# A change to a kernel

A Trainium2 kernel in raw Bass for eight cores. Each change is traced through the code before it is run; then its result is given, and at the end why.

## The inputs

From the reference program:

~~~python
kernel_name = 'mk_seq_postln_d1_jaxref_4096_0b775b'
def setup_inputs(seed: int = 0):
    np.random.seed(seed)
    _w = jnp.asarray
    def _L0_attn_setup():
        import math
        import jax, jax.numpy as jnp
        import numpy as np
        NH, NKV, HD, THETA = (32, 8, 128, 500000.0)
        def rotate_half(x):
            x1, x2 = jnp.split(x, 2, axis=-1)
            return jnp.concatenate((-x2, x1), axis=-1)
        def rope_cos_sin(seq_len, dim, base, dtype):
            inv_freq = 1.0 / base ** (jnp.arange(0, dim, 2, dtype=jnp.float32) / dim)
            t = jnp.arange(seq_len, dtype=jnp.float32)
            freqs = jnp.outer(t, inv_freq)
            emb = jnp.concatenate((freqs, freqs), -1)
            return (jnp.cos(emb).astype(dtype), jnp.sin(emb).astype(dtype))
        def attention(x, wq, wk, wv, wo):
            B, S, H = x.shape
            n_rep = NH // NKV
            q = (x @ wq.T).reshape(B, S, NH, HD).transpose(0, 2, 1, 3)
            k = (x @ wk.T).reshape(B, S, NKV, HD).transpose(0, 2, 1, 3)
            v = (x @ wv.T).reshape(B, S, NKV, HD).transpose(0, 2, 1, 3)
            cos, sin = rope_cos_sin(S, HD, THETA, x.dtype)
            cos = cos[None, None]
            sin = sin[None, None]
            q = q * cos + rotate_half(q) * sin
            k = k * cos + rotate_half(k) * sin
            k = jnp.repeat(k, n_rep, axis=1)
            v = jnp.repeat(v, n_rep, axis=1)
            scores = jnp.einsum('bhqd,bhkd->bhqk', q, k) / math.sqrt(HD)
            causal = jnp.tril(jnp.ones((S, S), dtype=bool))
            scores = jnp.where(causal, scores, jnp.finfo(scores.dtype).min)
            probs = jax.nn.softmax(scores, axis=-1)
            out = jnp.einsum('bhqk,bhkd->bhqd', probs, v)
            out = out.transpose(0, 2, 1, 3).reshape(B, S, H)
            return out @ wo.T
        key = jax.random.key(seed)
        ks = jax.random.split(key, 5)
        B, S, H = (1, 2048, 4096)
        sc = 1.0 / math.sqrt(H)
        return {'x': jax.random.normal(ks[0], (B, S, H), jnp.float32), 'wq': jax.random.normal(ks[1], (H, H), jnp.float32) * sc, 'wk': jax.random.normal(ks[2], (NKV * HD, H), jnp.float32) * sc, 'wv': jax.random.normal(ks[3], (NKV * HD, H), jnp.float32) * sc, 'wo': jax.random.normal(ks[4], (H, H), jnp.float32) * sc}
    _L0_attn_in = _L0_attn_setup()
    def _L0_ffn_setup():
        import jax, jax.numpy as jnp
        import numpy as np
        key = jax.random.key(seed)
        k1, k2 = jax.random.split(key)
        B, S, D_IN, D_OUT = (4, 2048, 4096, 4096)
        input = jax.random.normal(k1, (B, S, D_IN), dtype=jnp.float32)
        bound = 1.0 / np.sqrt(D_IN)
        weight = jax.random.uniform(k2, (D_OUT, D_IN), dtype=jnp.float32, minval=-bound, maxval=bound)
        scale_param = jnp.ones((D_OUT,), dtype=jnp.float32)
        return {'input': input, 'weight': weight, 'scale_param': scale_param}
    _L0_ffn_in = _L0_ffn_setup()
    _d = {
        "L0_attn_x": _L0_attn_in["x"],
        "L0_attn_wq": _L0_attn_in["wq"],
        "L0_attn_wk": _L0_attn_in["wk"],
        "L0_attn_wv": _L0_attn_in["wv"],
        "L0_attn_wo": _L0_attn_in["wo"],
        "L0_ffn_weight": _L0_ffn_in["weight"],
        "L0_ffn_scale_param": _L0_ffn_in["scale_param"],
    }
    _x0 = _d["L0_attn_x"]
    _d["L0_attn_x"] = jax.random.normal(jax.random.fold_in(jax.random.key(seed), 1), (8, 2048, 4096), dtype=_x0.dtype)
    del _x0
    return _d
~~~

## The kernel

This version passes the check below. Parts that the changes do not touch are left out, as marked.

~~~python
import math
from contextlib import ExitStack
import numpy as np
import concourse.bass as bass
import concourse.mybir as mybir
from concourse.bass_utils import run_bass_kernel_spmd
F32 = mybir.dt.float32
BF16 = mybir.dt.bfloat16
FP8 = mybir.dt.float8e4
AF = mybir.ActivationFunctionType
ALU = mybir.AluOpType
AX = mybir.AxisListType
S, D = 2048, 4096
NH, NKV, HD = 32, 8, 128
GQ = NH // NKV
IC = D // 128
ISCALE = 1.0 / math.sqrt(HD)
NG = NH * 4
PAIRS0 = (0, 2, 6, 12)
N_PAIR = NH * 20
N_QT = 6
N_TILE = 288
def pair_of(p):
    h, i = divmod(p, 20)
    qc = max(q for q in range(4) if PAIRS0[q] <= i)
    return h, qc, 2 * (i - PAIRS0[qc])
def select_no(p):
    h, qc, j0 = pair_of(p)
    return 2 * (h * 4 + qc) + (j0 - 4 * qc) // 2 if j0 >= 4 * qc else None
def last_pair(gi):
    return (gi // 4) * 20 + PAIRS0[gi % 4] + 2 * (gi % 4) + 1
def first_pair(gi):
    return (gi // 4) * 20 + PAIRS0[gi % 4]
TILES = [(k, 0, c) for p in (0, 2) for k in "kvq" for c in (p, p + 1)]
SLOT_TILES = [()]
# ... lines 36 to 42 left out
N_PROJ = len(TILES)
ROPE_NO, VT_NO = {}, {}
# ... lines 45 to 49 left out
ROPE_Q = {(_x[1], _x[2]): ROPE_NO[_t] for _t, _x in enumerate(TILES) if _x[0] == "q"}
ROPE_K = {(_x[1], _x[2]): ROPE_NO[_t] for _t, _x in enumerate(TILES) if _x[0] == "k"}
STRIPS = [("k", 0), ("v", 0), ("q", 0)] + [TILES[t][:2] for t in range(12, N_PROJ, 4)]
def schedule():
    signed = 0
    steps, later = [("start", 0, 0, 32), ("start", 1, 0, 12), ("turn", 0), ("start", 1, 12, 32)], []
    tick, scored = 0, []
    later.append((4, ("turn", 1)))
    def flush():
        for x in sorted([x for x in later if x[0] <= tick], key=lambda x: x[0]):
            later.remove(x)
            steps.append(x[1])
            if x[1][0] == "den":
                later.append((tick + 1, ("norm", x[1][1])))
    def product():
        p = scored.pop(0)
        steps.append(("product", p))
        h, qc, j = pair_of(p)
        if j == 4 * qc + 2:
            later.append((tick + 1, ("out", h * 4 + qc)))
            later.append((tick + 2, ("den", h * 4 + qc)))
    for s in range(1, NH + 1):
        if s < NH:
            pieces = [("piece", t, q) for t in SLOT_TILES[s] for q in range(4)]
        else:
            pieces = [("early", u, c, min(c + 4, 30)) for c in range(0, 30, 4) for u in range(2)]
        pairs = range((s - 1) * 20, s * 20)
        n = max(len(pieces), len(pairs))
        i0 = 6 if s == 1 else 0
        for i in range(n):
            for p in pairs[max(i - i0, 0) * len(pairs) // (n - i0):max(i + 1 - i0, 0) * len(pairs) // (n - i0)]:
                steps.append(("score", p))
                if pair_of(p)[2] >= 4 * pair_of(p)[1]:
                    steps.append(("select", p))
                if p:
                    steps.append(("acc", p - 1))
                if len(scored) == 2:
                    product()
                scored.append(p)
            for x in pieces[i * len(pieces) // n:(i + 1) * len(pieces) // n]:
                steps.append(x)
                if x[0] == "piece" and x[2] == 3 and TILES[x[1]][0] == "v" and VT_NO[x[1]] % 2:
                    later.append((tick + 2, ("turn", VT_NO[x[1]] // 2)))
            j, i1 = divmod(i, 15)
            if j < (len(pieces) // 32 * 2 or s in (4, 8, 12, 16)):
                if i1 in (2, 9):
                    steps.append(("abs", signed + j, i1 // 9))
                elif i1 in (4, 11):
                    steps.append(("sign", signed + j, i1 // 11))
                elif i1 == 13:
                    steps.append(("scale", signed + j))
            tick += 1
            flush()
        signed += len(pieces) // 32 * 2 or s in (4, 8, 12, 16)
    steps.append(("acc", N_PAIR - 1))
    while scored:
        tick += 1
        product()
    while later:
        tick += 1
        flush()
    return steps
STEPS = schedule()
RING = {x: i for i, x in enumerate(x for x in STEPS if x[0] in ("score", "den", "turn", "scale"))}
N_RING = len(RING)
LATE = ([("w", k, w) for w in range(32) for k in (0, 1)] + [("w", k, w) for w in range(32) for k in (2, 3)]
        + [("f", k, w) for w in range(32) for k in (0, 1)] + [("f", k, w) for k in (2, 3, 4) for w in range(32)])
def tokens(stage, k):
    return (k * 512, 512) if stage == "w" or k < 3 else (768 + k * 256, 256)
TILE_NO = {x: u for u, x in enumerate(LATE)}
LATE_STRIPS = [(u, u + 1) for u in range(0, 192, 2)] + [(u, u) for u in range(192, N_TILE)]
STRIP_OF = {u: n for n, (a, b) in enumerate(LATE_STRIPS) for u in (a, b)}
NORMS = [("w", 0), ("w", 1), ("w", 2), ("w", 3), ("f", 0), ("f", 1), ("f", 2), ("f", 3), ("f", 4)]
LAST_OF = [TILE_NO[a, k, 31] for a, k in NORMS]
SUMS_AT = [x + 2 if i < 6 else x + 1 for i, x in enumerate(LAST_OF)]
def norm_items():
    queue, out = [], []
    for u in range(N_TILE):
        n = 1 if u < 192 and u % 8 or 224 <= u < 256 else 2
        out.append(queue[:n] if len(queue) else [])
        queue = queue[n:]
        for m, at in enumerate(SUMS_AT):
            if at == u:
                queue += [(m, w) for w in range(32)]
    queue += [(8, w) for w in range(32)]
    return out + [queue]
ITEMS = norm_items()
ITEM_NO = {x: i for i, x in enumerate(x for y in ITEMS for x in y)}
def build_nc():
    nc = bass.Bass("TRN2", target_bir_lowering=False, dynamic_dma_scratch_size=8192)
    dt = nc.dram_tensor
    i_xt = dt("xt", [IC, 128, S], F32, kind="ExternalInput").ap()
    i_wq = dt("wq_s", [NH, 128, D], F32, kind="ExternalInput").ap()
    i_wk = dt("wk_s", [NKV, 128, D], F32, kind="ExternalInput").ap()
    i_wv = dt("wv_s", [NKV, 128, D], F32, kind="ExternalInput").ap()
    i_wo = dt("wo_s", [IC, 128, D], F32, kind="ExternalInput").ap()
    i_wf = dt("wf_s", [IC, 128, D], F32, kind="ExternalInput").ap()
    i_sp = dt("sp", [128, IC], F32, kind="ExternalInput").ap()
    i_cos = dt("ropecos", [128, S], F32, kind="ExternalInput").ap()
    i_sin2 = dt("ropesin2", [128, S], F32, kind="ExternalInput").ap()
    i_eye = dt("eye128", [128, 128], F32, kind="ExternalInput").ap()
    o_out = dt("out", [IC, 128, S], F32, kind="ExternalOutput").ap()
    d_at = dt("attn_scr", [NH, 128, S], BF16, kind="Internal").ap()
    d_sg = dt("sgn_scr", [IC, 128, D], FP8, kind="Internal").ap()
    d_wo = dt("wo_scr", [IC, 128, D], BF16, kind="Internal").ap()
    d_xa = dt("xa_scr", [IC, 128, S], F32, kind="Internal").ap()
# ... lines 156 to 159 left out
    def sem(name):
        return en(nc.semaphore(name))
    def sems(name, n):
        return [en(nc.semaphore(f"{name}{j}")) for j in range(n)]
    l_const, l_rope, l_sp = sem("l_const"), sem("l_rope"), sem("l_sp")
    l_x, l_s0 = sems("l_x", 2 * IC), sems("l_s0_", 8)
    l_ws, l_wf, l_sgst, l_att = sems("l_ws", 2), sem("l_wf"), sem("l_sgst"), sems("l_att", 2)
    l_wo, l_wl, l_sg, l_out = sem("l_wo"), sems("l_wl", 3), sems("l_sg", 4), sem("l_out")
    l_ah, l_xn, l_xast = sems("l_ah", 10), sems("l_xn", 3), sems("l_xast", 3)
    l_xl, l_nst = sems("l_xl", 3), sems("l_nst", 3)
    g_sel, v_one, t_proj, v_mul, v_rope, a_vt = sem("g_sel"), sem("v_one"), sem("t_proj"), sem("v_mul"), sem("v_rope"), sem("a_vt")
    t_ring, a_ring, a_rcp = sem("t_ring"), sem("a_ring"), sem("a_rcp")
    t_pv, a_pv = sem("t_pv"), sem("a_pv")
    v_sum, v_acc, v_accb, g_att = sem("v_sum"), sem("v_acc"), sem("v_accb"), sem("g_att")
    v_abs, a_sgn, v_cs = sem("v_abs"), sem("a_sgn"), sem("v_cs")
    t_late, v_tf, v_xa, a_sq = sem("t_late"), sem("v_tf"), sem("v_xa"), sem("a_sq")
# ... lines 176 to 178 left out
    XT = sx.enter_context(nc.sbuf_tensor("xtb", [128, IC * S], BF16))
    WS = [sx.enter_context(nc.sbuf_tensor(f"ws{j}", [128, D], BF16)) for j in range(2)]
    sx.close()
    YF = en(nc.sbuf_tensor("yfb", [128, IC * 512], F32))
    en(nc.sbuf_tensor("yfpad", [128, IC * 512], F32))
    W8 = [en(nc.sbuf_tensor(f"sgb{j}", [128, D], FP8)) for j in range(4)]
    EYEB = en(nc.sbuf_tensor("eyeb", [128, 128], BF16))
    ONE128 = en(nc.sbuf_tensor("one128", [128, 128], BF16))
    ONE32 = en(nc.sbuf_tensor("one32", [128, 128], F32))
    CSC = en(nc.sbuf_tensor("csc", [128, IC], F32))
    SPC = en(nc.sbuf_tensor("spc", [128, IC], F32))
    sa = ExitStack()
    ea = sa.enter_context
    COS = ea(nc.sbuf_tensor("cosb", [128, S], F32))
    SIN2 = ea(nc.sbuf_tensor("sin2b", [128, S], F32))
    s0 = ExitStack()
    FIRST = [s0.enter_context(nc.sbuf_tensor(f"first{j}", [128, D], BF16)) for j in range(2)]
    s0.close()
    WF = ea(nc.sbuf_tensor("wf", [128, D // 2], BF16))
    SG = ea(nc.sbuf_tensor("sg", [128, D // 2], FP8))
    PB = [ea(nc.sbuf_tensor(f"pb{j}", [128, 1024], BF16)) for j in range(3)]
    PVS = [ea(nc.sbuf_tensor(f"pvs{j}", [128, 512], F32)) for j in range(2)]
    KT = [ea(nc.sbuf_tensor(f"kt{j}", [128, S], BF16)) for j in range(2)]
    VB = [ea(nc.sbuf_tensor(f"vb{j}", [128, S], BF16)) for j in range(2)]
    QT = [ea(nc.sbuf_tensor(f"qt{j}", [128, 512], BF16)) for j in range(N_QT)]
    ACC = ea(nc.sbuf_tensor("acc", [128, 512], F32))
    ACCB = [ea(nc.sbuf_tensor(f"accb{j}", [128, 512], BF16)) for j in range(2)]
    RDB = [ea(nc.sbuf_tensor(f"rdb{j}", [128, 512], F32)) for j in range(2)]
    ATTN = [ea(nc.sbuf_tensor(f"attn{j}", [128, 512], BF16)) for j in range(2)]
    TMP1 = ea(nc.sbuf_tensor("tmp1", [128, 512], F32))
    VTS = [ea(nc.sbuf_tensor(f"vts{j}", [128, 512], BF16)) for j in range(2)]
    ABSP = ea(nc.sbuf_tensor("absp", [128, 256], F32))
    sa.close()
    sl = ExitStack()
    el = sl.enter_context
    WS.append(el(nc.sbuf_tensor("ws2", [128, D], BF16)))
    XN = [el(nc.sbuf_tensor(f"xn{j}", [128, 512], F32)) for j in range(3)]
    XA = [el(nc.sbuf_tensor(f"xa{j}", [128, 512], F32)) for j in range(3)]
    SQ = [el(nc.sbuf_tensor(f"sq{j}", [128, 512], F32)) for j in range(2)]
    TF = [el(nc.sbuf_tensor(f"tf{j}", [128, 512], F32)) for j in range(2)]
    XL = [el(nc.sbuf_tensor(f"xl{j}", [128, 512], F32)) for j in range(3)]
    NY = [el(nc.sbuf_tensor(f"ny{j}", [128, 512], F32)) for j in range(3)]
    ACS = [el(nc.sbuf_tensor(f"acs{j}", [128, 512], F32)) for j in range(2)]
    ACQ = [el(nc.sbuf_tensor(f"acq{j}", [128, 512], F32)) for j in range(2)]
    MEAN = [el(nc.sbuf_tensor(f"mean{j}", [128, 512], F32)) for j in range(2)]
    RSTD = [el(nc.sbuf_tensor(f"rstd{j}", [128, 512], F32)) for j in range(2)]
    MSQ = el(nc.sbuf_tensor("msq", [128, 512], F32))
    YX = el(nc.sbuf_tensor("yx", [128, 4 * 512], F32))
    sl.close()
    HALF = [XT[:, p * IC * 1024:(p + 1) * IC * 1024] for p in range(2)]
    def rows(k, c, stage="w"):
        t0, nt = tokens(stage, k)
        c0 = c * 1024 + t0 % 1024
        return HALF[t0 // 1024][:, c0:c0 + nt]
    PJ = [en(nc.psum_tensor(f"pj{j}", [128, 512], F32)) for j in range(2)]
    SR = [en(nc.psum_tensor(f"sr{j}", [128, 1024], F32)) for j in range(2)]
    PV = [en(nc.psum_tensor(f"pv{j}", [128, 512], F32)) for j in range(2)]
    LATE_BANKS = [PJ[0][:], PJ[1][:], SR[0][:, 0:512], SR[0][:, 512:1024], SR[1][:, 0:512], SR[1][:, 512:1024]]
    START_BANKS = [SR[0][:, 0:512], SR[0][:, 512:1024], PJ[0][:], PJ[1][:], SR[1][:, 0:512], SR[1][:, 512:1024],
                   PV[0][:], PV[1][:], PJ[0][:], PJ[1][:], SR[0][:, 0:512], SR[0][:, 512:1024]]
    def proj_bank(t):
        return START_BANKS[t] if t < 12 else PJ[t % 2][:]
    def ring_bank(e):
        return SR[e % 2 if e else 1]
    def proj_evacuated(eng, t):
        if t in VT_NO:
            eng.wait_ge(a_vt, VT_NO[t] + 1)
        else:
            eng.wait_ge(v_rope, ROPE_NO[t] + 1)
    def strip(n):
        return WS[n % 3] if n < 64 else W8[(n + 2) % 4]
    def strip_landed(eng, n):
        if n < 64:
            eng.wait_ge(l_wl[n % 3], 16 * (n // 3 + 1))
        else:
            eng.wait_ge(l_sg[n % 4], 16 * (n // 4 - 15))
    def width(u):
        return tokens(*LATE[u][:2])[1]
    def sum_of(u):
        stage, k, w = LATE[u]
        if u < 192:
            return XA[u % 3][:]
        if k == 2:
            return YF[:, w * 512:w * 512 + 512]
        if k == 4:
            return YF[:, 6144 + w * 256:6400 + w * 256]
        return YX[:, w * 256:w * 256 + 256] if w < 8 else YF[:, (w - 8) * 256:(w - 7) * 256]
    def tile_stored(eng, u):
        eng.wait_ge(l_xast[u % 3], 16 * (u // 3 + 1))
    def item_stored(eng, n):
        eng.wait_ge(l_nst[n % 3], 16 * (n // 3 + 1))
    def exponentials_ready(eng, p):
        if select_no(p) is None:
            eng.wait_ge(a_ring, RING["score", p] + 1)
        else:
            eng.wait_ge(g_sel, select_no(p) + 1)
    def tensor_program(t):
        t.wait_ge(v_one, 2)
        t.wait_ge(l_const, 16)
        def start(p, c0, c1):
            for c in range(c0, c1):
                if p == 0 and c % 4 == 0:
                    t.wait_ge(l_s0[c // 4], 48)
                t.wait_ge(l_x[p * IC + c], 16)
                for i in range(6):
                    tile = p * 6 + i
# ... lines 285 to 289 left out
                    if c == IC - 1:
                        mm.then_inc(t_proj, 1)
        def piece(tile, q):
            n, ch = tile // 4, TILES[tile][2]
            if q == 0:
                t.wait_ge(l_ws[n % 2], 16 * ((n - 1) // 2))
                proj_evacuated(t, tile - 2 if tile >= 14 else tile - 4)
            for c in range(q * 8, q * 8 + 8):
                mm = t.matmul(proj_bank(tile), WS[n % 2][:, c * 128:(c + 1) * 128], rows(ch, c),
                              start=(c == 0), stop=(c == IC - 1))
            if q == 3:
                mm.then_inc(t_proj, 1)
        def ring_free(e):
            if e == 0:
                t.wait_ge(v_rope, 4)
            elif e == 1:
                t.wait_ge(a_ring, 1)
            elif e == 2:
                t.wait_ge(v_rope, 8)
            else:
                t.wait_ge(a_ring, e - 1)
        def score(p):
            h, qc, j0 = pair_of(p)
            e = RING["score", p]
# ... lines 314 to 317 left out
            for j in (j0, j0 + 1):
                c0 = max(0, j - 4 * qc) * 128
                po = (j % 2) * 512
                mm = t.matmul(ring_bank(e)[:, po + c0:po + 512], kt[:, j * 128:(j + 1) * 128],
                              QT[gi % N_QT][:, c0:512], start=True, stop=True)
            mm.then_inc(t_ring, 1)
        def product(p):
            h, qc, j0 = pair_of(p)
            gi, vb = h * 4 + qc, VB[(h // GQ) % 2]
            exponentials_ready(t, p)
            if j0 == 0:
                t.wait_ge(a_ring, RING["turn", (h // GQ) * 2 + qc // 2] + 1)
                if gi >= 2:
                    t.wait_ge(a_pv, gi - 1)
                else:
                    t.wait_ge(v_rope, 5 + gi)
            for j in (j0, j0 + 1):
                c0 = max(0, j - 4 * qc) * 128
                po = (j % 2) * 512
                mm = t.matmul(PV[gi % 2][:, c0:512], vb[:, j * 128:(j + 1) * 128], PB[p % 3][:, po + c0:po + 512],
                              start=(j == 0), stop=(j == 4 * qc + 3))
            if j0 == 4 * qc + 2:
                mm.then_inc(t_pv, 1)
        def den(gi):
            e = RING["den", gi]
            ring_free(e)
            t.wait_ge(v_accb, gi + 1)
            t.matmul(ring_bank(e)[:, 0:512], ONE128[:], ACCB[gi % 2][:], start=True, stop=True).then_inc(t_ring, 1)
        def turn(k):
            e = RING["turn", k]
            ring_free(e)
            t.wait_ge(a_vt, 2 * k + 2)
            for b in range(8):
                mm = t.matmul(ring_bank(e)[:, b * 128:(b + 1) * 128], VTS[b // 4][:, b % 4 * 128:b % 4 * 128 + 128],
                              EYEB[:], start=True, stop=True)
            mm.then_inc(t_ring, 1)
        def scale(w):
            e = RING["scale", w]
            ring_free(e)
            t.wait_ge(v_abs, 2 * w + 2)
            t.matmul(ring_bank(e)[:, 0:1], ABSP[:, 0:128], ONE32[:, 0:1], start=True, stop=False)
            t.matmul(ring_bank(e)[:, 0:1], ABSP[:, 128:256], ONE32[:, 0:1], start=False,
                     stop=True).then_inc(t_ring, 1)
        def late(u, c0, c1):
            stage, k, w = LATE[u]
            n = STRIP_OF[u]
            if c0 == 0:
                strip_landed(t, n)
                if u < 2:
                    proj_evacuated(t, N_PROJ - 2 + u)
                elif u < 6:
                    t.wait_ge(a_ring, N_RING)
                elif u < 134:
                    t.wait_ge(v_xa, u - 5)
                else:
                    t.wait_ge(v_tf, u - 5 - 128)
                if stage == "f" and w == 0:
                    t.wait_ge(a_y1, ITEM_NO[min(k, 3), 31] + 1)
            for c in range(c0, c1):
                if stage == "w" and w == 0:
                    if c % 8 == 0:
                        t.wait_ge(l_ah[k // 2 * 5 + c // 8], 16)
                    elif c == 30:
                        t.wait_ge(l_ah[k // 2 * 5 + 4], 16)
                    elif c == 31:
                        t.wait_ge(g_att, NG - 3 + k)
                mm = t.matmul(LATE_BANKS[u % 6][:, 0:width(u)], strip(n)[:, c * 128:(c + 1) * 128], rows(k, c, stage),
                              start=(c == 0), stop=(c == IC - 1))
            if c1 == IC:
                mm.then_inc(t_late, 1)
        def sums(m):
            k = NORMS[m][1] % 2
            t.wait_ge(v_acs, LAST_OF[m] + 1)
            t.wait_ge(v_acq, LAST_OF[m] + 1)
            if m == 0:
                t.wait_ge(a_pv, NG)
            else:
                t.wait_ge(v_mv, 4 * m)
            n = tokens(*NORMS[m])[1]
            t.matmul(PV[0][:, 0:n], ONE32[:], ACS[k][:, 0:n], start=True, stop=True)
            t.matmul(PV[1][:, 0:n], ONE32[:], ACQ[k][:, 0:n], start=True, stop=True).then_inc(t_stat, 1)
        for x in STEPS:
            if x[0] == "start":
# ... lines 401 to 405 left out
            elif x[0] == "product":
                product(x[1])
            elif x[0] == "den":
                den(x[1])
            elif x[0] == "turn":
                turn(x[1])
            elif x[0] == "scale":
                scale(x[1])
            elif x[0] == "early":
                late(*x[1:])
        for u in range(N_TILE):
            late(u, 30 if u < 2 else 0, IC)
            for m in range(9):
                if SUMS_AT[m] == u:
                    sums(m)
        sums(8)
    def vector_program(v):
        v.memset(ONE128[:], 1.0).then_inc(v_one, 1)
        v.memset(ONE32[:], 1.0).then_inc(v_one, 1)
        v.wait_ge(l_rope, 32)
        def rope(tile):
# ... lines 427 to 430 left out
            else:
                dst = QT[(i * 4 + ch) % N_QT][:]
            v.wait_ge(t_proj, tile + 1)
            if r >= 1:
                v.wait_ge(v_rope, r)
# ... lines 436 to 440 left out
            if kind == "k" and i >= 2:
                v.wait_ge(t_ring, RING["score", last_pair((4 * i - 5) * 4 + 3)] + 1)
            if kind == "q" and i * 4 + ch >= N_QT:
                v.wait_ge(t_ring, RING["score", last_pair(i * 4 + ch - N_QT)] + 1)
            v.tensor_add(dst, TMP1[:], psum).then_inc(v_rope, 1)
        n_sum = 0
        def accumulate(p):
            nonlocal n_sum
            h, qc, j0 = pair_of(p)
            gi, pb = h * 4 + qc, PB[p % 3]
            c0, c1 = max(0, j0 - 4 * qc) * 128, max(0, j0 + 1 - 4 * qc) * 128
            exponentials_ready(v, p)
            if n_sum:
                v.wait_ge(v_sum, n_sum)
            if gi >= 1 and j0 == 0:
                v.wait_ge(v_accb, gi)
            if j0 == 0 and qc > 0:
                v.tensor_add(ACC[:], pb[:, 0:512], pb[:, 512:1024]).then_inc(v_acc, 1)
            else:
                if j0 == 0:
                    v.tensor_copy(ACC[:], pb[:, 0:512]).then_inc(v_sum, 1)
                else:
                    v.wait_ge(v_acc, p)
                    v.tensor_add(ACC[:, c0:512], ACC[:, c0:512], pb[:, c0:512]).then_inc(v_sum, 1)
                n_sum += 1
                v.wait_ge(v_sum, n_sum)
                v.tensor_add(ACC[:, c1:512], ACC[:, c1:512], pb[:, 512 + c1:1024]).then_inc(v_acc, 1)
            if j0 == 4 * qc + 2:
                v.wait_ge(v_acc, p + 1)
                if gi >= 2:
                    v.wait_ge(t_ring, RING["den", gi - 2] + 1)
                v.tensor_copy(ACCB[gi % 2][:], ACC[:]).then_inc(v_accb, 1)
        def absolute(w, half):
            v.wait_ge(l_wf, 16 * (2 * w + half + 1))
            if w >= 1:
                v.wait_ge(t_ring, RING["scale", w - 1] + 1)
            v.tensor_reduce(ABSP[:, half * 128:(half + 1) * 128], WF[:].rearrange("p (c o) -> p o c", c=16),
                            AX.X, ALU.add, apply_absolute_value=True).then_inc(v_abs, 1)
        for x in STEPS:
            if x[0] == "start" and x[3] == IC:
                for tile in (0, 1, 4, 5):
                    rope(x[1] * 6 + tile)
            elif x[0] == "piece" and x[2] == 3 and x[1] in ROPE_NO:
                rope(x[1])
            elif x[0] == "acc":
                accumulate(x[1])
            elif x[0] == "abs":
                absolute(x[1], x[2])
        v.wait_ge(a_ring, N_RING)
        v.wait_ge(l_sp, 16)
        v.tensor_scalar(CSC[:], CSC[:], 1.0 / D, 1e-8, op0=ALU.mult, op1=ALU.max).then_inc(v_cs, 1)
        v.wait_ge(v_cs, 1)
        v.tensor_tensor(CSC[:], CSC[:], SPC[:], op=ALU.mult).then_inc(v_cs, 1)
        v.wait_ge(v_cs, 2)
        v.wait_ge(g_att, NG)
        for j in range(2):
            v.wait_ge(l_att[j], 16 * (NG - 4) // 2)
        v.wait_ge(a_rcp, NG)
        v.wait_ge(l_sgst, 32 * IC)
        def evacuate(u):
            stage, k, w = LATE[u]
            nt = width(u)
            v.wait_ge(t_late, u + 1)
            if stage == "f":
                if u >= 130:
                    v.wait_ge(v_xa, u - 1)
                v.tensor_scalar(TF[u % 2][:, 0:nt], LATE_BANKS[u % 6][:, 0:nt], CSC[:, w:w + 1], 1.0e6,
                                op0=ALU.mult, op1=ALU.min).then_inc(v_tf, 1)
            v.wait_ge(l_xn[u % 3], 16 * (u // 3 + 1))
            if 3 <= u < 192:
                tile_stored(v, u - 3)
                v.wait_ge(a_sq, u - 2)
                v.wait_ge(v_acs, u - 2)
            if (stage, k) == ("f", 3) and w >= 8:
                v.wait_ge(v_ny, ITEM_NO[6, (w - 8) // 2] + 1)
            if (stage, k) == ("f", 4):
                v.wait_ge(v_ny, ITEM_NO[6, 12 + w // 2] + 1)
            if stage == "f":
                v.wait_ge(v_tf, u + 1 - 128)
                v.scalar_tensor_tensor(sum_of(u), TF[u % 2][:, 0:nt], -1.0e6, XN[u % 3][:, 0:nt],
                                       op0=ALU.max, op1=ALU.add).then_inc(v_xa, 1)
            else:
                v.tensor_add(XA[u % 3][:], LATE_BANKS[u % 6], XN[u % 3][:]).then_inc(v_xa, 1)
        def norm_before(u):
            stage, k, w = LATE[u]
            i = NORMS.index((stage, k))
            return i - 2 if w == 0 and i >= 2 else None
# ... lines 528 to 547 left out
        def moments(m):
# ... lines 549 to 554 left out
            v.tensor_scalar_mul(mean, PV[0][:, 0:nt], 1.0 / D).then_inc(v_mv, 1)
            v.tensor_scalar(rstd, PV[1][:, 0:nt], 1.0 / D, 1.0e-5, op0=ALU.mult, op1=ALU.add).then_inc(v_mv, 1)
            v.wait_ge(v_mv, 4 * m + 2)
            v.tensor_tensor(MSQ[:, 0:nt], mean, mean, op=ALU.mult).then_inc(v_mv, 1)
# ... lines 559 to 603 left out
    def scalar_program(s):
        def value_tile(tile):
            k = VT_NO[tile]
            s.wait_ge(t_proj, tile + 1)
            if k >= 2:
                s.wait_ge(t_ring, RING["turn", k // 2 - 1] + 1)
            s.copy(VTS[k % 2][:], proj_bank(tile)).then_inc(a_vt, 1)
        def exponential(p):
            h, qc, j0 = pair_of(p)
            e = RING["score", p]
            ps, pb = ring_bank(e), PB[p % 3]
            s.wait_ge(t_ring, e + 1)
            if p >= 3:
                s.wait_ge(v_acc, p - 2)
            if j0 >= 4 * qc:
                c0, c1 = (j0 - 4 * qc) * 128, (j0 + 1 - 4 * qc) * 128
                s.activation(pb[:, c0:512], ps[:, c0:512], AF.Exp, scale=ISCALE)
                s.activation(pb[:, 512 + c1:1024], ps[:, 512 + c1:1024], AF.Exp,
                             scale=ISCALE).then_inc(a_ring, 1)
            else:
                s.activation(pb[:], ps[:], AF.Exp, scale=ISCALE).then_inc(a_ring, 1)
        def output(gi):
            s.wait_ge(t_pv, gi + 1)
            if gi >= 2:
                s.wait_ge(g_att, gi - 1)
            s.copy(PVS[gi % 2][:], PV[gi % 2][:]).then_inc(a_pv, 1)
        def reciprocal(gi):
            e = RING["den", gi]
            s.wait_ge(t_ring, e + 1)
            if gi >= 2:
                s.wait_ge(g_att, gi - 1)
            s.activation(RDB[gi % 2][:], ring_bank(e)[:, 0:512], AF.Ln).then_inc(a_ring, 1)
            s.wait_ge(a_ring, e + 1)
            s.activation(RDB[gi % 2][:], RDB[gi % 2][:], AF.Exp, scale=-1.0).then_inc(a_rcp, 1)
        def turned(k):
            e, g, c0 = RING["turn", k], k // 2, k % 2 * 1024
            s.wait_ge(t_ring, e + 1)
            s.copy(VB[g % 2][:, c0:c0 + 1024], ring_bank(e)[:]).then_inc(a_ring, 1)
        def sign(w, half):
            n = 2 * w + half
            s.wait_ge(v_abs, n + 1)
            if n >= 1:
                s.wait_ge(l_sgst, 16 * n)
            s.activation(SG[:], WF[:], AF.Sign, saturate=False).then_inc(a_sgn, 1)
        def scale(w):
            e = RING["scale", w]
            s.wait_ge(t_ring, e + 1)
            s.copy(CSC[:, w:w + 1], ring_bank(e)[:, 0:1]).then_inc(a_ring, 1)
        for x in STEPS:
            if x[0] == "start" and x[3] == IC:
                for tile in (2, 3):
                    value_tile(x[1] * 6 + tile)
            elif x[0] == "piece" and x[2] == 3 and x[1] in VT_NO:
                value_tile(x[1])
            elif x[0] == "score":
                exponential(x[1])
            elif x[0] == "out":
                output(x[1])
            elif x[0] == "den":
                reciprocal(x[1])
            elif x[0] == "turn":
                turned(x[1])
            elif x[0] == "sign":
                sign(x[1], x[2])
            elif x[0] == "scale":
                scale(x[1])
        def square(u):
            s.wait_ge(v_xa, u + 1)
            if u >= 2:
                s.wait_ge(v_acq, u - 1)
            s.activation(SQ[u % 2][:, 0:width(u)], sum_of(u), AF.Square).then_inc(a_sq, 1)
        def rstd(m):
            k, nt = NORMS[m][1] % 2, tokens(*NORMS[m])[1]
            r = RSTD[k][:, 0:nt]
            s.wait_ge(v_mv, 4 * m + 4)
            s.activation(r, r, AF.Ln).then_inc(a_ln, 1)
            s.wait_ge(a_ln, m + 1)
            s.activation(r, r, AF.Exp, scale=-0.5).then_inc(a_r, 1)
        def operand(m, w):
            n, k = ITEM_NO[m, w], NORMS[m][1]
            s.wait_ge(v_ny, n + 1)
            s.wait_ge(t_late, 64 * (k // 2 + 1))
            c0 = w * 1024 + (k % 2) * 512
            s.copy(HALF[k // 2][:, c0:c0 + 512], NY[n % 3][:]).then_inc(a_y1, 1)
        for u in range(N_TILE):
            square(u)
# ... lines 690 to 696 left out
    def sync_program(y):
        def output_weights(n):
            w = LATE[LATE_STRIPS[n][0]][2]
            y.wait_ge(l_wo, 16 * (w + 1))
            if n >= 3:
                y.wait_ge(t_late, LATE_STRIPS[n - 3][1] + 1)
            y.dma_start(out=WS[n % 3][:], in_=d_wo[w]).then_inc(l_wl[n % 3], 16)
        def attention_output(p, q):
            h0, h1 = ((0, 8), (8, 16), (16, 24), (24, 30), (30, 31))[q]
            y.dma_start(out=HALF[p][:, h0 * 1024:h1 * 1024].rearrange("p (c s) -> p c s", c=h1 - h0),
                        in_=d_at[h0:h1, :, p * 1024:(p + 1) * 1024].rearrange("c p s -> p c s")
                        ).then_inc(l_ah[p * 5 + q], 16)
# ... lines 709 to 713 left out
                src = i_xt
            else:
                src = d_y1
                item_stored(y, ITEM_NO[min(k, 3), w])
            t0, nt = tokens(stage, k)
            y.dma_start(out=XN[u % 3][:, 0:nt], in_=src[w][:, t0:t0 + nt]).then_inc(l_xn[u % 3], 16)
        y.wait_ge(l_x[8], 16)
        y.dma_start(out=COS[:], in_=i_cos).then_inc(l_rope, 16)
        y.dma_start(out=SIN2[:], in_=i_sin2).then_inc(l_rope, 16)
        y.dma_start(out=SPC[:], in_=i_sp).then_inc(l_sp, 16)
        for x in STEPS:
            if x[0] == "norm":
                gi = x[1]
                h, qc = gi // 4, gi % 4
                if h < NH - 1:
                    y.wait_ge(g_att, gi + 1)
                    y.dma_start(out=d_at[h][:, qc * 512:(qc + 1) * 512], in_=ATTN[gi % 2][:]
                                ).then_inc(l_att[gi % 2], 16)
                if (h, qc) == (NH - 2, 3):
                    for j in range(2):
                        y.wait_ge(l_att[j], 16 * (NG - 4) // 2)
                    for p in range(2):
                        attention_output(p, 4)
            elif x[0] == "sign":
                w, half = x[1], x[2]
                y.wait_ge(a_sgn, 2 * w + half + 1)
                y.dma_start(out=d_sg[w][:, half * 2048:(half + 1) * 2048], in_=SG[:]).then_inc(l_sgst, 16)
            elif x[0] == "piece" and x[1:] == (N_PROJ - 2, 0):
                y.wait_ge(t_proj, N_PROJ - 2)
                output_weights(0)
                for j in range(2):
                    y.wait_ge(l_att[j], 16 * (NG - 8) // 2)
                for q in range(4):
                    attention_output(0, q)
            elif x[0] == "early" and x[1:3] == (0, 0):
                y.wait_ge(t_proj, N_PROJ)
                output_weights(1)
                y.wait_ge(v_rope, len(ROPE_NO))
                output_weights(2)
                for u in range(2):
                    residual(u)
                for q in range(4):
                    attention_output(1, q)
        y.wait_ge(g_att, NG)
        y.wait_ge(a_ring, N_RING)
        y.wait_ge(t_ring, N_RING)
        y.wait_ge(a_rcp, NG)
        y.wait_ge(l_sgst, 32 * IC)
        def item_load(n, m, w):
            stage, k = NORMS[m]
            if n >= 3:
                y.wait_ge(v_ny, n - 2)
            tile_stored(y, TILE_NO[stage, k, w])
            y.dma_start(out=XL[n % 3][:], in_=(d_xa if stage == "w" else d_yf)[w][:, k * 512:(k + 1) * 512]
                        ).then_inc(l_xl[n % 3], 16)
        def signs(n):
            if n < 68:
                y.wait_ge(t_late, LATE_STRIPS[61 if n < 66 else 63][1] + 1)
            else:
                y.wait_ge(t_late, LATE_STRIPS[n - 4][1] + 1)
            y.dma_start(out=W8[(n + 2) % 4][:], in_=d_sg[LATE[LATE_STRIPS[n][0]][2]]).then_inc(l_sg[n % 4], 16)
        for u in range(N_TILE):
            n = STRIP_OF[u] + 2
# ... lines 777 to 785 left out
        for j in range(3):
            y.wait_ge(l_nst[j], 16 * len(range(j, ITEM_NO[8, 0], 3)))
        y.wait_ge(l_out, 16 * 4)
    def gpsimd_program(g):
        g.dma_start(out=EYEB[:], in_=i_eye).then_inc(l_const, 16)
        def weights_strip(n):
            src, i = {"q": i_wq, "k": i_wk, "v": i_wv}[STRIPS[n][0]], STRIPS[n][1]
            if n >= 4:
                g.wait_ge(t_proj, max(4 * (n - 1), 12))
            g.dma_start(out=WS[n % 2][:], in_=src[i]).then_inc(l_ws[n % 2], 16)
        for p in range(2):
            for c in range(IC):
                if p == 0 and c % 4 == 0:
                    cols = slice(c * 128, c * 128 + 512)
                    for st, src in ((FIRST[0], i_wk), (FIRST[1], i_wv), (WS[0], i_wq)):
                        g.dma_start(out=st[:, cols], in_=src[0][:, cols]).then_inc(l_s0[c // 4], 16)
                if (p, c) == (1, 24):
                    weights_strip(3)
                g.dma_start(out=HALF[p][:, c * 1024:(c + 1) * 1024], in_=i_xt[c][:, p * 1024:(p + 1) * 1024]
                            ).then_inc(l_x[p * IC + c], 16)
        def weights(w, half):
            n = 2 * w + half
            if n >= 1:
                g.wait_ge(a_sgn, n)
                g.wait_ge(v_abs, n)
            g.dma_start(out=WF[:], in_=i_wf[w][:, half * 2048:(half + 1) * 2048]).then_inc(l_wf, 16)
        def normalize(gi):
            h, qc = gi // 4, gi % 4
            g.wait_ge(a_rcp, gi + 1)
            g.wait_ge(a_pv, gi + 1)
            if h == NH - 1:
                g.wait_ge(t_proj, N_PROJ)
                dst = rows(qc, h)
            else:
                dst = ATTN[gi % 2][:]
                if gi >= 2:
                    g.wait_ge(l_att[gi % 2], 16 * (gi // 2))
            g.tensor_tensor(dst, PVS[gi % 2][:], RDB[gi % 2][:], op=ALU.mult).then_inc(g_att, 1)
        def select(p):
            h, qc, j0 = pair_of(p)
            c0 = (j0 - 4 * qc) * 128
            blocks = PB[p % 3][:, c0:c0 + 768].rearrange("p (b s) -> p b s", b=6)[:, 0:6:5, :]
            g.wait_ge(a_ring, RING["score", p] + 1)
            g.affine_select(blocks, blocks, pattern=[[0, 2], [1, 128]], compare_op=ALU.is_ge, fill=0.0,
                            base=0, channel_multiplier=-1).then_inc(g_sel, 1)
        g.wait_ge(t_proj, 12)
        weights(0, 0)
        g.dma_start(out=d_wo[0], in_=i_wo[0]).then_inc(l_wo, 16)
        for x in STEPS:
            if x[0] == "piece" and x[2] == 0 and x[1] % 4 == 0:
                n = x[1] // 4
                if 4 <= n + 1 < len(STRIPS):
                    weights_strip(n + 1)
                if TILES[x[1]][0] == "q":
                    w = TILES[x[1]][1]
                    g.dma_start(out=d_wo[w], in_=i_wo[w]).then_inc(l_wo, 16)
            elif x[0] == "select":
                select(x[1])
            elif x[0] == "norm":
                normalize(x[1])
            elif x[0] == "sign" and x[1:] != (31, 1):
                weights(*divmod(2 * x[1] + x[2] + 1, 2))
        def tile_store(u):
            stage, k, w = LATE[u]
            g.wait_ge(v_xa, u + 1)
            g.dma_start(out=(d_xa if stage == "w" else d_yf)[w][:, k * 512:(k + 1) * 512],
                        in_=XA[u % 3][:]).then_inc(l_xast[u % 3], 16)
        def last_store(w):
            g.wait_ge(v_ny, ITEM_NO[8, 0] + w // 8 + 1)
            g.dma_start(out=o_out[w:w + 8, :, 1792:2048].rearrange("w p s -> p w s"),
                        in_=YF[:, 6144 + w * 256:6144 + (w + 8) * 256].rearrange("p (w s) -> p w s", w=8)
                        ).then_inc(l_out, 16)
        def item_store(n, m, w):
            stage, k = NORMS[m]
            t0, nt = tokens(stage, k)
            g.wait_ge(v_ny, n + 1)
            g.dma_start(out=(d_y1 if stage == "w" else o_out)[w][:, t0:t0 + nt],
                        in_=NY[n % 3][:, 0:nt]).then_inc(l_nst[n % 3], 16)
# ... lines 864 to 878 left out
_NC_CACHE = None
def _strips(w):
    n = w.shape[0] // 128
    return np.ascontiguousarray(w.reshape(n, 128, IC, 128).transpose(0, 3, 2, 1)).reshape(n, 128, D)
def _host_prep(L0_attn_x, L0_attn_wq, L0_attn_wk, L0_attn_wv, L0_attn_wo,
# ... lines 884 to 890 left out
    sinT = np.sin(emb).astype(np.float32).T
    sin2 = sinT.copy()
    sin2[0:64, :] *= -1.0
    sin2 = np.ascontiguousarray(sin2)
    eye = np.eye(128, dtype=np.float32)
    shared = {
        "wq_s": _strips(L0_attn_wq), "wk_s": _strips(L0_attn_wk), "wv_s": _strips(L0_attn_wv),
        "wo_s": _strips(L0_attn_wo), "wf_s": _strips(L0_ffn_weight),
        "sp": np.ascontiguousarray(L0_ffn_scale_param.reshape(IC, 128).T),
        "ropecos": cosT, "ropesin2": sin2, "eye128": eye,
    }
    per_core = []
    for b in range(8):
        m = dict(shared)
# ... lines 905 to 907 left out
def kernel(L0_attn_x, L0_attn_wq, L0_attn_wk, L0_attn_wv, L0_attn_wo,
# ... lines 909 to 917 left out
    if _NC_CACHE is None:
        _NC_CACHE = build_nc()
# ... lines 920 to 924 left out
~~~

## The check

Each version is built for the chip and then run in the instruction-level simulator with its race detector on. The run must end, and the outputs must be finite and agree with the reference within bounds. A version can fail by a data race, a semaphore race, a deadlock, NaN or inf, wrong values, a read of memory that it has not written, or a refusal by the build. The simulator fills memory that was never written with NaN and refuses most reads of bytes that still belong to an earlier tile.

## Change 1, to the kernel above

~~~diff
--- before.py
+++ after.py
@@ -86,18 +86,23 @@
                 if len(scored) == 2:
                     product()
                 scored.append(p)
-            for x in pieces[i * len(pieces) // n:(i + 1) * len(pieces) // n]:
+            if s == NH - 1:
+                some = pieces[8 * i // 5:8 * (i + 1) // 5] if i < 5 else pieces[
+                    8 + 8 * (i - 5) // 15:8 + 8 * (i - 4) // 15]
+            else:
+                some = pieces[i * len(pieces) // n:(i + 1) * len(pieces) // n]
+            for x in some:
                 steps.append(x)
                 if x[0] == "piece" and x[2] == 3 and TILES[x[1]][0] == "v" and VT_NO[x[1]] % 2:
                     later.append((tick + 2, ("turn", VT_NO[x[1]] // 2)))
             j, i1 = divmod(i, 15)
             if j < (len(pieces) // 32 * 2 or s in (4, 8, 12, 16)):
-                if i1 in (2, 9):
-                    steps.append(("abs", signed + j, i1 // 9))
-                elif i1 in (4, 11):
-                    steps.append(("sign", signed + j, i1 // 11))
-                elif i1 == 13:
-                    steps.append(("scale", signed + j))
+                if i1 in (2, 6, 10, 14):
+                    steps.append(("sign", signed + j, i1 // 4))
+                elif i1 in (0, 4, 8, 12):
+                    steps.append(("abs", signed + j, i1 // 4))
+                elif i1 in (1, 5, 9, 13):
+                    steps.append(("rowload", signed + j, i1 // 4))
             tick += 1
             flush()
         signed += len(pieces) // 32 * 2 or s in (4, 8, 12, 16)
@@ -110,7 +115,7 @@
         flush()
     return steps
 STEPS = schedule()
-RING = {x: i for i, x in enumerate(x for x in STEPS if x[0] in ("score", "den", "turn", "scale"))}
+RING = {x: i for i, x in enumerate(x for x in STEPS if x[0] in ("score", "den", "turn"))}
 N_RING = len(RING)
 LATE = ([("w", k, w) for w in range(32) for k in (0, 1)] + [("w", k, w) for w in range(32) for k in (2, 3)]
         + [("f", k, w) for w in range(32) for k in (0, 1)] + [("f", k, w) for k in (2, 3, 4) for w in range(32)])
@@ -121,7 +126,7 @@
 STRIP_OF = {u: n for n, (a, b) in enumerate(LATE_STRIPS) for u in (a, b)}
 NORMS = [("w", 0), ("w", 1), ("w", 2), ("w", 3), ("f", 0), ("f", 1), ("f", 2), ("f", 3), ("f", 4)]
 LAST_OF = [TILE_NO[a, k, 31] for a, k in NORMS]
-SUMS_AT = [x + 2 if i < 6 else x + 1 for i, x in enumerate(LAST_OF)]
+SUMS_AT = [x + (2 if i < 6 else 4 if i == 6 else 1) for i, x in enumerate(LAST_OF)]
 def norm_items():
     queue, out = [], []
     for u in range(N_TILE):
@@ -144,6 +149,7 @@
     i_wv = dt("wv_s", [NKV, 128, D], F32, kind="ExternalInput").ap()
     i_wo = dt("wo_s", [IC, 128, D], F32, kind="ExternalInput").ap()
     i_wf = dt("wf_s", [IC, 128, D], F32, kind="ExternalInput").ap()
+    i_wr = dt("wf_r", [IC, 128, D], F32, kind="ExternalInput").ap()
     i_sp = dt("sp", [128, IC], F32, kind="ExternalInput").ap()
     i_cos = dt("ropecos", [128, S], F32, kind="ExternalInput").ap()
     i_sin2 = dt("ropesin2", [128, S], F32, kind="ExternalInput").ap()
@@ -164,6 +170,7 @@
     l_const, l_rope, l_sp = sem("l_const"), sem("l_rope"), sem("l_sp")
     l_x, l_s0 = sems("l_x", 2 * IC), sems("l_s0_", 8)
     l_ws, l_wf, l_sgst, l_att = sems("l_ws", 2), sem("l_wf"), sem("l_sgst"), sems("l_att", 2)
+    l_wr = sem("l_wr")
     l_wo, l_wl, l_sg, l_out = sem("l_wo"), sems("l_wl", 3), sems("l_sg", 4), sem("l_out")
     l_ah, l_xn, l_xast = sems("l_ah", 10), sems("l_xn", 3), sems("l_xast", 3)
     l_xl, l_nst = sems("l_xl", 3), sems("l_nst", 3)
@@ -194,8 +201,8 @@
     s0 = ExitStack()
     FIRST = [s0.enter_context(nc.sbuf_tensor(f"first{j}", [128, D], BF16)) for j in range(2)]
     s0.close()
-    WF = ea(nc.sbuf_tensor("wf", [128, D // 2], BF16))
-    SG = ea(nc.sbuf_tensor("sg", [128, D // 2], FP8))
+    WF = ea(nc.sbuf_tensor("wf", [128, D // 4], BF16))
+    SG = ea(nc.sbuf_tensor("sg", [128, D // 4], FP8))
     PB = [ea(nc.sbuf_tensor(f"pb{j}", [128, 1024], BF16)) for j in range(3)]
     PVS = [ea(nc.sbuf_tensor(f"pvs{j}", [128, 512], F32)) for j in range(2)]
     KT = [ea(nc.sbuf_tensor(f"kt{j}", [128, S], BF16)) for j in range(2)]
@@ -207,7 +214,8 @@
     ATTN = [ea(nc.sbuf_tensor(f"attn{j}", [128, 512], BF16)) for j in range(2)]
     TMP1 = ea(nc.sbuf_tensor("tmp1", [128, 512], F32))
     VTS = [ea(nc.sbuf_tensor(f"vts{j}", [128, 512], BF16)) for j in range(2)]
-    ABSP = ea(nc.sbuf_tensor("absp", [128, 256], F32))
+    WR = ea(nc.sbuf_tensor("wr", [128, D // 4], F32))
+    ABSP = ea(nc.sbuf_tensor("absp", [128, 4 * IC], F32))
     sa.close()
     sl = ExitStack()
     el = sl.enter_context
@@ -351,13 +359,6 @@
                 mm = t.matmul(ring_bank(e)[:, b * 128:(b + 1) * 128], VTS[b // 4][:, b % 4 * 128:b % 4 * 128 + 128],
                               EYEB[:], start=True, stop=True)
             mm.then_inc(t_ring, 1)
-        def scale(w):
-            e = RING["scale", w]
-            ring_free(e)
-            t.wait_ge(v_abs, 2 * w + 2)
-            t.matmul(ring_bank(e)[:, 0:1], ABSP[:, 0:128], ONE32[:, 0:1], start=True, stop=False)
-            t.matmul(ring_bank(e)[:, 0:1], ABSP[:, 128:256], ONE32[:, 0:1], start=False,
-                     stop=True).then_inc(t_ring, 1)
         def late(u, c0, c1):
             stage, k, w = LATE[u]
             n = STRIP_OF[u]
@@ -409,8 +410,6 @@
                 den(x[1])
             elif x[0] == "turn":
                 turn(x[1])
-            elif x[0] == "scale":
-                scale(x[1])
             elif x[0] == "early":
                 late(*x[1:])
         for u in range(N_TILE):
@@ -470,12 +469,11 @@
                 if gi >= 2:
                     v.wait_ge(t_ring, RING["den", gi - 2] + 1)
                 v.tensor_copy(ACCB[gi % 2][:], ACC[:]).then_inc(v_accb, 1)
-        def absolute(w, half):
-            v.wait_ge(l_wf, 16 * (2 * w + half + 1))
-            if w >= 1:
-                v.wait_ge(t_ring, RING["scale", w - 1] + 1)
-            v.tensor_reduce(ABSP[:, half * 128:(half + 1) * 128], WF[:].rearrange("p (c o) -> p o c", c=16),
-                            AX.X, ALU.add, apply_absolute_value=True).then_inc(v_abs, 1)
+        def absolute(w, q):
+            n = 4 * w + q
+            v.wait_ge(l_wr, 16 * (n + 1))
+            v.tensor_reduce(ABSP[:, q * IC + w:q * IC + w + 1], WR[:], AX.X, ALU.add,
+                            apply_absolute_value=True).then_inc(v_abs, 1)
         for x in STEPS:
             if x[0] == "start" and x[3] == IC:
                 for tile in (0, 1, 4, 5):
@@ -486,17 +484,23 @@
                 accumulate(x[1])
             elif x[0] == "abs":
                 absolute(x[1], x[2])
+        v.wait_ge(v_abs, 4 * IC)
+        v.tensor_add(CSC[:], ABSP[:, 0:IC], ABSP[:, IC:2 * IC]).then_inc(v_cs, 1)
+        v.tensor_add(ABSP[:, 2 * IC:3 * IC], ABSP[:, 2 * IC:3 * IC], ABSP[:, 3 * IC:4 * IC]).then_inc(v_cs, 1)
+        v.wait_ge(v_cs, 2)
+        v.tensor_add(CSC[:], CSC[:], ABSP[:, 2 * IC:3 * IC]).then_inc(v_cs, 1)
+        v.wait_ge(v_cs, 3)
         v.wait_ge(a_ring, N_RING)
         v.wait_ge(l_sp, 16)
         v.tensor_scalar(CSC[:], CSC[:], 1.0 / D, 1e-8, op0=ALU.mult, op1=ALU.max).then_inc(v_cs, 1)
-        v.wait_ge(v_cs, 1)
+        v.wait_ge(v_cs, 4)
         v.tensor_tensor(CSC[:], CSC[:], SPC[:], op=ALU.mult).then_inc(v_cs, 1)
-        v.wait_ge(v_cs, 2)
+        v.wait_ge(v_cs, 5)
         v.wait_ge(g_att, NG)
         for j in range(2):
             v.wait_ge(l_att[j], 16 * (NG - 4) // 2)
         v.wait_ge(a_rcp, NG)
-        v.wait_ge(l_sgst, 32 * IC)
+        v.wait_ge(l_sgst, 64 * IC)
         def evacuate(u):
             stage, k, w = LATE[u]
             nt = width(u)
@@ -639,16 +643,12 @@
             e, g, c0 = RING["turn", k], k // 2, k % 2 * 1024
             s.wait_ge(t_ring, e + 1)
             s.copy(VB[g % 2][:, c0:c0 + 1024], ring_bank(e)[:]).then_inc(a_ring, 1)
-        def sign(w, half):
-            n = 2 * w + half
-            s.wait_ge(v_abs, n + 1)
+        def sign(w, q):
+            n = 4 * w + q
+            s.wait_ge(l_wf, 16 * (n + 1))
             if n >= 1:
                 s.wait_ge(l_sgst, 16 * n)
             s.activation(SG[:], WF[:], AF.Sign, saturate=False).then_inc(a_sgn, 1)
-        def scale(w):
-            e = RING["scale", w]
-            s.wait_ge(t_ring, e + 1)
-            s.copy(CSC[:, w:w + 1], ring_bank(e)[:, 0:1]).then_inc(a_ring, 1)
         for x in STEPS:
             if x[0] == "start" and x[3] == IC:
                 for tile in (2, 3):
@@ -665,8 +665,6 @@
                 turned(x[1])
             elif x[0] == "sign":
                 sign(x[1], x[2])
-            elif x[0] == "scale":
-                scale(x[1])
         def square(u):
             s.wait_ge(v_xa, u + 1)
             if u >= 2:
@@ -717,12 +715,20 @@
                 item_stored(y, ITEM_NO[min(k, 3), w])
             t0, nt = tokens(stage, k)
             y.dma_start(out=XN[u % 3][:, 0:nt], in_=src[w][:, t0:t0 + nt]).then_inc(l_xn[u % 3], 16)
+        def weight_rows(n):
+            if n >= 1:
+                y.wait_ge(v_abs, n)
+            y.dma_start(out=WR[:], in_=i_wr[n // 4][:, n % 4 * 1024:(n % 4 + 1) * 1024]).then_inc(l_wr, 16)
         y.wait_ge(l_x[8], 16)
         y.dma_start(out=COS[:], in_=i_cos).then_inc(l_rope, 16)
         y.dma_start(out=SIN2[:], in_=i_sin2).then_inc(l_rope, 16)
         y.dma_start(out=SPC[:], in_=i_sp).then_inc(l_sp, 16)
+        y.wait_ge(l_x[2 * IC - 1], 16)
+        weight_rows(0)
         for x in STEPS:
-            if x[0] == "norm":
+            if x[0] == "rowload" and x[1:] != (IC - 1, 3):
+                weight_rows(4 * x[1] + x[2] + 1)
+            elif x[0] == "norm":
                 gi = x[1]
                 h, qc = gi // 4, gi % 4
                 if h < NH - 1:
@@ -735,9 +741,9 @@
                     for p in range(2):
                         attention_output(p, 4)
             elif x[0] == "sign":
-                w, half = x[1], x[2]
-                y.wait_ge(a_sgn, 2 * w + half + 1)
-                y.dma_start(out=d_sg[w][:, half * 2048:(half + 1) * 2048], in_=SG[:]).then_inc(l_sgst, 16)
+                w, q = x[1], x[2]
+                y.wait_ge(a_sgn, 4 * w + q + 1)
+                y.dma_start(out=d_sg[w][:, q * 1024:(q + 1) * 1024], in_=SG[:]).then_inc(l_sgst, 16)
             elif x[0] == "piece" and x[1:] == (N_PROJ - 2, 0):
                 y.wait_ge(t_proj, N_PROJ - 2)
                 output_weights(0)
@@ -758,7 +764,8 @@
         y.wait_ge(a_ring, N_RING)
         y.wait_ge(t_ring, N_RING)
         y.wait_ge(a_rcp, NG)
-        y.wait_ge(l_sgst, 32 * IC)
+        y.wait_ge(l_sgst, 64 * IC)
+        y.wait_ge(v_abs, 4 * IC)
         def item_load(n, m, w):
             stage, k = NORMS[m]
             if n >= 3:
@@ -803,12 +810,10 @@
                     weights_strip(3)
                 g.dma_start(out=HALF[p][:, c * 1024:(c + 1) * 1024], in_=i_xt[c][:, p * 1024:(p + 1) * 1024]
                             ).then_inc(l_x[p * IC + c], 16)
-        def weights(w, half):
-            n = 2 * w + half
+        def weights(n):
             if n >= 1:
                 g.wait_ge(a_sgn, n)
-                g.wait_ge(v_abs, n)
-            g.dma_start(out=WF[:], in_=i_wf[w][:, half * 2048:(half + 1) * 2048]).then_inc(l_wf, 16)
+            g.dma_start(out=WF[:], in_=i_wf[n // 4][:, n % 4 * 1024:(n % 4 + 1) * 1024]).then_inc(l_wf, 16)
         def normalize(gi):
             h, qc = gi // 4, gi % 4
             g.wait_ge(a_rcp, gi + 1)
@@ -829,7 +834,7 @@
             g.affine_select(blocks, blocks, pattern=[[0, 2], [1, 128]], compare_op=ALU.is_ge, fill=0.0,
                             base=0, channel_multiplier=-1).then_inc(g_sel, 1)
         g.wait_ge(t_proj, 12)
-        weights(0, 0)
+        weights(0)
         g.dma_start(out=d_wo[0], in_=i_wo[0]).then_inc(l_wo, 16)
         for x in STEPS:
             if x[0] == "piece" and x[2] == 0 and x[1] % 4 == 0:
@@ -843,8 +848,8 @@
                 select(x[1])
             elif x[0] == "norm":
                 normalize(x[1])
-            elif x[0] == "sign" and x[1:] != (31, 1):
-                weights(*divmod(2 * x[1] + x[2] + 1, 2))
+            elif x[0] == "abs" and x[1:] != (0, 0):
+                weights(4 * x[1] + x[2])
         def tile_store(u):
             stage, k, w = LATE[u]
             g.wait_ge(v_xa, u + 1)
@@ -895,6 +900,7 @@
     eye = np.eye(128, dtype=np.float32)
     shared = {
         "wq_s": _strips(L0_attn_wq), "wk_s": _strips(L0_attn_wk), "wv_s": _strips(L0_attn_wv),
+        "wf_r": np.ascontiguousarray(L0_ffn_weight.reshape(IC, 128, D)),
         "wo_s": _strips(L0_attn_wo), "wf_s": _strips(L0_ffn_weight),
         "sp": np.ascontiguousarray(L0_ffn_scale_param.reshape(IC, 128).T),
         "ropecos": cosT, "ropesin2": sin2, "eye128": eye,
~~~

### Trace

1. The hunks, in diff order.
 - `schedule`: slot `s == NH - 1` spreads its pieces 8 over i<5 and 8 over the rest. `abs`, `rowload` and `sign` become four quarters each, and `scale` steps vanish.
 - `RING` loses `scale`. `SUMS_AT[6]` moves from 224 to 227.
 - New input `wf_r` and new semaphore `l_wr`.
 - `WF` goes from 4096 to 2048 bytes per partition and `SG` from 2048 to 1024. `WR` (4096) is new, and `ABSP` goes from 1024 to 512.
 - Tensor and scalar lose `scale`. Vector's `absolute` reduces `WR`, and `CSC` is summed on vector.
 - Scalar's `sign` waits on `l_wf`. Sync gets `weight_rows` and stores quarters. GpSimd's `weights(n)` loads quarters. The host supplies `wf_r`.

2. Slot 31. The 31 slots hold 180 tiles: 124 q tiles and 56 k/v tiles. The passing code's 32 sign units fit as 14 double slots (28) plus 4, so the last slot should have 16 pieces and n = 20. SLOT_TILES is partly unprinted. The slices at i<5 are 0,1,3,4,6,8, then 8 more up to 16, so none is lost. Could sync's earlier `piece (190,0)` wait on a store that it issues later? It falls at i = 6. `product(599)` runs at i = 1, `den(119)` is flushed at the end of i = 2 and `norm(119)` at the end of i = 3. The wait `16 * (NG - 8) // 2` = 960 is therefore met by stores already issued.

3. Sign quarters. `weights(n)` waits `a_sgn >= n` before refilling `WF`, and `sign` waits `16 * (n + 1)`. n = 0: loaded before STEPS. n = 1: `abs` at i1 = 4 follows `sign` 0 at i1 = 2. n = 127: `l_wf >= 2048`. `SG` reuse waits `l_sgst >= 16 * n`, so one store is in flight at a time. 128 stores give 2048 = `64 * IC`.

4. Row quarters. `weight_rows(n)` waits `v_abs >= n`, and `absolute` waits `l_wr >= 16 * (n + 1)`. Load 1 is issued at rowload i1 = 1, after abs 0 at i1 = 0; load 127 comes from (31,2), and (31,3) is skipped. `absolute` writes `[128,1]` at `q * IC + w`, 128 distinct columns. `wf_r` row `w*128+p` matches the `sp` layout. All operands lie in SBUF.

5. `CSC`. Two adds raise `v_cs` to 2, the third to 3, then 4 and 5; each reader waits. All 128 columns of `ABSP` are written before `v_abs >= 4 * IC`. Removing `scale` takes tensor, scalar and vector waits together; RING numbers stay consecutive, so `ring_free(e)`'s `e - 1` still names the right evacuation.

6. `SUMS_AT[6]` = 227. Norm 5's items end at u = 225, and item (6,0) falls at 228. Evacuating f3 w = 8 (u = 232) needs (6,0); w = 31 (u = 255) needs (6,11), issued at 239. f4 w = 31 (u = 287) needs (6,27), issued at 255. Item 31 falls at 257, and norm 7's items follow from 258. The order holds; `moments` is partly unprinted.

7. Space, in bytes. Fixed: 131072 + 16384 + 1280 = 148736. The `sa` part: 16384 + 2048 + 1024 + 6144 + 4096 + 8192 + 8192 + 6144 + 2048 + 2048 + 4096 + 2048 + 2048 + 2048 + 4096 + 512 = 71168. Total 219904, against 229376 − 8192, less small reserves: about 221,000. The printed tensors fit with about 1,100 bytes to spare.

8. The aliasing under `s0`. `FIRST` is opened after `SIN2` and closed, so the next tensors lie over its 16384 bytes. Before the change: `WF` 4096 + `SG` 2048 + `PB` 6144 + `PVS` 4096 = 16384, so `KT[0]` began exactly at the end of `FIRST[1]`. Now: 2048 + 1024 + 6144 + 4096 = 13312. `KT[0]` covers 13312 to 17408, and its first 3072 bytes lie inside `FIRST[1]` (8192 to 16384), at columns 2560 to 4095, that is chunks c = 20 to 31.

9. Is `FIRST[1]` still live when `KT[0]` is written? It holds wv strip 0 and is loaded only at p = 0; no other load of those strips appears for p = 1. TILES 0 to 11 are k, v, q for c = 0,1 and then c = 2,3, so `("start", 1, 0, 12)` and `("start", 1, 12, 32)` need the same wv strip for tiles 8 and 9. The selection lines in `start` are left out, but printed code stages wv strip 0 nowhere else.

10. First trips. After `("start", 0, 0, 32)` vector runs `rope(0)` and `rope(1)`, which fill 512-column k chunks 0 and 1, bytes 13312 to 15360: chunks 20 to 27 of `FIRST[1]`. `rope` waits `t_proj >= tile + 1`, from pass 0 only. Nothing makes it wait for pass 1's reads. Bank reuse by tiles 10 and 11 may make tensor wait for these ropes in unprinted lines; then tensor reads overwritten weights in order, which is wrong values in V for tokens 1024 and up.

11. Last trips. `rope(6)` writes k chunk 2, bytes 15360 to 16384: chunks 28 to 31. Its printed wait is `t_proj >= 7`, raised by tile 6's c = 31 matmul. Tiles 8 and 9 read `FIRST[1]` chunk 31 (16128 to 16384) after that matmul in tensor's order, and increment `t_proj` to 9 and 10. Does another wait close it? `v_rope >= r` is vector's own count, and the k wait for `last_pair` applies only for i >= 2. The Trainium skill's overview states that engines are independent and that unsynchronised access to the same memory is a hazard. The vector write and the tensor read are unordered.

12. Weighing. The quarter pipelines, `CSC`, the late shift and slot 31 close. The shrink of `WF` and `SG` moves `KT[0]` onto live wv weights. Overwritten weights would also give wrong values, but the race detector meets an unordered vector write against tensor reads of `FIRST[1]`, so the forecast is a data race.

Verdict before the run: it fails with a data race (chance of passing: 6 in 100).

### Result

The version read memory that it had not written, or went out of bounds.

~~~text
RuntimeError: Attempt to read data for sbuf tensor first1 (id: 23) accessed memory that's potentially conflicting with
  - kt0 (line 208, 
~~~

## Trying a fix

Steps 8 to 11 found it. The message's "first1" is FIRST[1], which pass 1 still reads; "kt0" is KT[0], moved onto its last 3072 bytes by the smaller WF and SG. The message is cut after kt0's line. A repair needs 3072 bytes of late-written tensors ahead of KT; RDB gives 4096.

~~~diff
--- before.py
+++ after.py
@@ -206,4 +206,5 @@
     PB = [ea(nc.sbuf_tensor(f"pb{j}", [128, 1024], BF16)) for j in range(3)]
     PVS = [ea(nc.sbuf_tensor(f"pvs{j}", [128, 512], F32)) for j in range(2)]
+    RDB = [ea(nc.sbuf_tensor(f"rdb{j}", [128, 512], F32)) for j in range(2)]
     KT = [ea(nc.sbuf_tensor(f"kt{j}", [128, S], BF16)) for j in range(2)]
     VB = [ea(nc.sbuf_tensor(f"vb{j}", [128, S], BF16)) for j in range(2)]
@@ -211,5 +212,4 @@
     ACC = ea(nc.sbuf_tensor("acc", [128, 512], F32))
     ACCB = [ea(nc.sbuf_tensor(f"accb{j}", [128, 512], BF16)) for j in range(2)]
-    RDB = [ea(nc.sbuf_tensor(f"rdb{j}", [128, 512], F32)) for j in range(2)]
     ATTN = [ea(nc.sbuf_tensor(f"attn{j}", [128, 512], BF16)) for j in range(2)]
     TMP1 = ea(nc.sbuf_tensor("tmp1", [128, 512], F32))
~~~

KT[0] now begins at byte 17408, past the 16384 of FIRST. RDB is first written by reciprocal(0), after a den matmul's t_ring count, and tensor issues that matmul after both passes. The space total stays 219904. Late tensors overlie other neighbours, but vector's waits on g_att, a_ring and a_rcp come before their first writes there. The quarter pipelines and the shifted SUMS_AT were not reached by the first run, so unprinted lines remain the main risk. Chance of passing: 86 in 100.

The patched version passed the check.

The pass confirms that `KT[0]`, now at byte 17408, is clear of `FIRST`, and that the quarter pipelines and the shifted `SUMS_AT` hold in the simulator; the patched version was not run on a chip. Reordering two allocations cures the fault. It adds no wait, keeps the space total and gives up no part of the change. The try's sentence on vector's waits does not cover every late tensor: `XL`, which now lies over the end of `PVS`, all of `RDB` and the start of `KT[0]`, is written by DMA in `item_load`, and sync's own waits on `g_att`, `a_ring`, `t_ring` and `a_rcp` hold those loads back.

## Why change 1 failed

`s0.close()` hands the 16384 bytes of `FIRST` to the tensors allocated next, so each of them must be written only after the last read beneath it. Before the change `WF`, `SG`, `PB` and `PVS` filled those bytes exactly, and `KT` needed no such wait.

Here the order is fixed: tensor runs `("turn", 0)` before `("start", 1, 12, 32)`, and `ring_free` makes it do `t.wait_ge(v_rope, 4)`. Both k ropes are complete before chunk 20 is read again; that this is the read refused is likely. A chip would be harmed too: by the code's own order it would multiply K values as weights (not run).

The trace in hindsight. Steps 8 and 9 found the overlap and the live strip correctly, and their byte counts hold. Step 10 left the order open. It said bank reuse "may make tensor wait for these ropes in unprinted lines", though a printed line fixes it: the `if e == 0:` branch of `ring_free`. The reads of chunks 20 to 27 in pass 1 thus follow the ropes' writes on every schedule.

Step 12 then ranked first the race of step 11, `rope(6)` against chunk 31, which comes after chunk 20. It also set the ordered case aside as wrong values, although the check says the simulator "refuses most reads of bytes that still belong to an earlier tile". Ranking the certain, earlier read first gives the reported result. The later race is possible in the failing version (not run); the patched version lacks it, since `KT[0]` is off `FIRST`.

To carry over. When a change resizes tensors allocated over a closed stack's space, re-add the offsets and find which tensor now covers the old, still-read bytes. Then check that the code orders each overwrite after the last such read. If nothing orders the two, they race; if a wait puts the overwrite before the read, the read gets the wrong bytes and this checker refuses most such reads outright.
